# A change to a kernel

A Trainium2 kernel in Tile for eight cores. Each change is traced through the code before it is run; then its result is given, and at the end why.

## The inputs

From the reference program:

~~~python
kernel_name = 'mk_xattn_ffn_d1_seqx_r4_4917d7'
~~~

The reference program's inputs, by name, type and shape, before any split over the cores:

~~~text
x: bfloat16 [16, 256, 256]
ctx_768: bfloat16 [16, 256, 192]
L0_xattn_w_q: bfloat16 [256, 1024]
L0_xattn_w_k: bfloat16 [192, 1024]
L0_xattn_w_v: bfloat16 [192, 1024]
L0_xattn_w_o: bfloat16 [1024, 256]
L0_xattn_b_o: bfloat16 [256]
L0_ffn_router_w: bfloat16 [256, 8]
L0_ffn_router_b: bfloat16 [8]
L0_ffn_w1: bfloat16 [8, 256, 1024]
L0_ffn_b1: bfloat16 [8, 1024]
L0_ffn_w2: bfloat16 [8, 1024, 256]
L0_ffn_b2: bfloat16 [8, 256]
~~~

## The kernel

This version passes the check below. Lines that stand in the diff are not repeated here, as marked.

~~~python
import concourse.bass as bass
from concourse import mybir
from concourse.alu_op_type import AluOpType as A
from concourse.bass import IndirectOffsetOnAxis
AF = mybir.ActivationFunctionType
AX = mybir.AxisListType
BF = mybir.dt.bfloat16
F32 = mybir.dt.float32
U32 = mybir.dt.uint32
# ... lines 10 to 17 stand in the diff
        "ctx_768": (CORES, None, None),
        "L0_ffn_w1": (CORES, None, None),
        "L0_ffn_b1": (CORES, None),
        "L0_ffn_w2": (CORES, None, None),
        "L0_ffn_b2": (CORES, None),
    }
def kernel(tc, ins, outs):
    nc = tc.nc
    out = outs[0]
    V, S, P, T = nc.vector, nc.scalar, nc.gpsimd, nc.tensor
    with (
        tc.sbuf_pool(name="const", bufs=1) as cp,
        tc.sbuf_pool(name="work", bufs=2) as wp,
        tc.sbuf_pool(name="prob", bufs=3) as pp,
        tc.psum_pool(name="ps_s", bufs=2) as ps_s,
        tc.psum_pool(name="ps_o", bufs=2) as ps_o,
# ... lines 34 to 126 stand in the diff
        xT = cp.tile([128, 2, 512], BF, name="xT")
        pc = ps_m.tile([128, 1024], BF, name="pc", tag="m")
        for k in range(2):
# ... lines 130 to 337 stand in the diff
~~~

## The check

Each version is built for the chip and then run in the instruction-level simulator with its race detector on. The run must end, and the outputs must be finite and agree with the reference within bounds. A version can fail by a data race, a semaphore race, a deadlock, NaN or inf, wrong values, a read of memory that it has not written, or a refusal by the build. The simulator fills memory that was never written with NaN and refuses most reads of bytes that still belong to an earlier tile. Tile gives a tile its slot at its first write; tiles of one tag take their slots in the order in which the code first writes them, while other ready work may be reordered; a deadlock over slots is found when the kernel is built.

## Change 1, to the kernel above

~~~diff
--- before.py
+++ after.py
@@ -10,8 +10,10 @@
 CORES = ("core_a", "core_b", "hbm")
 NT = 4
 NSL = 5
-CAP = 640
+ROW = 136
 EPS = 1e-5
+BIG = 65536.0
+CR = 1.5 * 2.0 ** 30
 def input_shard_spec():
     return {
         "x": (CORES, None, None),
@@ -34,93 +36,92 @@
         tc.psum_pool(name="ps_m", bufs=2) as ps_m,
         tc.tile_pool(name="dram", bufs=1, space=bass.MemoryType.DRAM) as dp,
     ):
-        ctx = cp.tile([128, NT, 192], BF, name="ctx")
-        nc.sync.dma_start(out=ctx[:], in_=ins["ctx_768"].rearrange("b (t p) d -> p (b t) d", p=128))
-        xt = cp.tile([128, NT, 256], BF, name="xt")
-        nc.scalar.dma_start(out=xt[:], in_=ins["x"].rearrange("b (t p) d -> p (b t) d", p=128))
-        wk0 = cp.tile([128, 1024], BF, name="wk0")
-        wk1 = cp.tile([64, 1024], BF, name="wk1")
-        wv0 = cp.tile([128, 1024], BF, name="wv0")
-        wv1 = cp.tile([64, 1024], BF, name="wv1")
-        wq = cp.tile([128, 2, 1024], BF, name="wq")
-        wo = cp.tile([128, 8, 256], BF, name="wo")
-        w1 = cp.tile([128, 2, 1024], BF, name="w1")
-        w2 = cp.tile([128, 8, 256], BF, name="w2")
-        nc.sync.dma_start(out=wk0[:], in_=ins["L0_xattn_w_k"][0:128, :])
-        nc.sync.dma_start(out=wk1[:], in_=ins["L0_xattn_w_k"][128:192, :])
-        nc.scalar.dma_start(out=wq[:], in_=ins["L0_xattn_w_q"].rearrange("(k p) n -> p k n", p=128))
-        nc.sync.dma_start(out=wv0[:], in_=ins["L0_xattn_w_v"][0:128, :])
-        nc.sync.dma_start(out=wv1[:], in_=ins["L0_xattn_w_v"][128:192, :])
-        bo = cp.tile([128, 256], BF, name="bo")
-        nc.sync.dma_start(out=bo[:], in_=ins["L0_xattn_b_o"][None, :].broadcast_to([128, 256]))
-        nc.sync.dma_start(out=wo[:], in_=ins["L0_xattn_w_o"].rearrange("(k p) n -> p k n", p=128))
-        rw = cp.tile([128, 2, 8], BF, name="rw")
-        nc.sync.dma_start(out=rw[:], in_=ins["L0_ffn_router_w"].rearrange("(k p) n -> p k n", p=128))
-        rb = cp.tile([128, 8], BF, name="rb")
-        nc.sync.dma_start(out=rb[:], in_=ins["L0_ffn_router_b"][None, :].broadcast_to([128, 8]))
-        b1 = cp.tile([128, 8], BF, name="b1")
-        nc.sync.dma_start(out=b1[:], in_=ins["L0_ffn_b1"].rearrange("o (m p) -> p (o m)", p=128))
-        b2 = cp.tile([1, 256], BF, name="b2")
-        nc.sync.dma_start(out=b2[:], in_=ins["L0_ffn_b2"][:, :])
-        nc.sync.dma_start(out=w1[:], in_=ins["L0_ffn_w1"].rearrange("o (k p) n -> p (o k) n", p=128))
-        nc.sync.dma_start(out=w2[:], in_=ins["L0_ffn_w2"].rearrange("o (k p) n -> p (o k) n", p=128))
+        pid = V.partition_id()
+        S.preload_act_table_set("natural_log_exp_and_others")
+        def load(eng, name, shape, src, dt=BF):
+            t = cp.tile(shape, dt, name=name)
+            eng.dma_start(out=t[:], in_=src)
+            return t
         onesb = cp.tile([128, 128], BF, name="onesb")
         P.memset(onesb[:], 1.0)
         ident = cp.tile([128, 128], BF, name="ident")
         P.affine_select(out=ident[:], in_=onesb[:], pattern=[[-1, 128]], compare_op=A.is_equal,
                         fill=0.0, base=0, channel_multiplier=1)
-        mhalf = cp.tile([128, NT], F32, name="mhalf")
-        P.memset(mhalf[:], -0.5)
-        zero = cp.tile([128, 8192], BF, name="zero")
-        P.memset(zero[:], 0.0)
+        ctx = load(nc.sync, "ctx", [128, NT, 192], ins["ctx_768"].rearrange("b (t p) d -> p (b t) d", p=128))
+        xt = load(nc.scalar, "xt", [128, NT, 256], ins["x"].rearrange("b (t p) d -> p (b t) d", p=128))
+        wk_src = ins["L0_xattn_w_k"].rearrange("(k p) n -> p k n", p=96)
+        wv_src = ins["L0_xattn_w_v"].rearrange("(k p) n -> p k n", p=96)
+        wq_src = ins["L0_xattn_w_q"].rearrange("(k p) n -> p k n", p=128)
+        wk, wv, wq = [], [], []
+        for h in range(2):
+            c = slice(h * 512, (h + 1) * 512)
+            wk.append(load(nc.sync, f"wk{h}", [96, 2, 512], wk_src[:, :, c]))
+            wq.append(load(nc.scalar if h == 0 else nc.sync, f"wq{h}", [128, 2, 512], wq_src[:, :, c]))
+            wv.append(load(nc.sync, f"wv{h}", [96, 2, 512], wv_src[:, :, c]))
+        bo = load(nc.sync, "bo", [128, 256], ins["L0_xattn_b_o"][None, :].broadcast_to([128, 256]))
+        rw = load(nc.sync, "rw", [128, 2, 8], ins["L0_ffn_router_w"].rearrange("(k p) n -> p k n", p=128))
+        rb = load(nc.sync, "rb", [128, 8], ins["L0_ffn_router_b"][None, :].broadcast_to([128, 8]))
+        wo = load(nc.sync, "wo", [128, 8, 256], ins["L0_xattn_w_o"].rearrange("(k p) n -> p k n", p=128))
+        b1 = load(nc.sync, "b1", [128, 8], ins["L0_ffn_b1"].rearrange("o (m p) -> p (o m)", p=128))
+        b2 = load(nc.sync, "b2", [1, 256], ins["L0_ffn_b2"][:, :])
+        w1 = load(nc.sync, "w1", [128, 2, 1024], ins["L0_ffn_w1"].rearrange("o (k p) n -> p (o k) n", p=128))
+        w2 = load(nc.sync, "w2", [128, 8, 256], ins["L0_ffn_w2"].rearrange("o (k p) n -> p (o k) n", p=128))
+        def konst(name, shape, dt, pattern, base, cm):
+            t = cp.tile(shape, dt, name=name)
+            P.iota(t[:], pattern=pattern, base=base, channel_multiplier=cm, allow_small_or_imprecise_dtypes=True)
+            return t
+        identf = cp.tile([128, 128], F32, name="identf")
+        P.tensor_copy(identf[:], ident[:])
+        xb = cp.tile([128, NT, 256], F32, name="xb")
+        P.tensor_tensor(xb[:], xt[:], bo[:, None, :].broadcast_to([128, NT, 256]), A.add)
         mones = cp.tile([128, 128], BF, name="mones")
         P.memset(mones[:], -1.0)
         ntri = cp.tile([128, 128], BF, name="ntri")
         P.affine_select(out=ntri[:], in_=mones[:], pattern=[[-1, 128]], compare_op=A.is_gt,
                         fill=0.0, base=0, channel_multiplier=1)
-        iota1 = cp.tile([128, 128], BF, name="iota1")
-        P.iota(iota1[:], pattern=[[1, 128]], base=1, channel_multiplier=0, allow_small_or_imprecise_dtypes=True)
-        iota5 = cp.tile([128, NSL], F32, name="iota5")
-        P.iota(iota5[:], pattern=[[1, NSL]], base=0, channel_multiplier=0, allow_small_or_imprecise_dtypes=True)
-        thr = cp.tile([128, 4], F32, name="thr")
-        P.iota(thr[:], pattern=[[128, 4]], base=128, channel_multiplier=0, allow_small_or_imprecise_dtypes=True)
-        kinds = cp.tile([128, 32, 5], F32, name="kinds")
-        P.iota(kinds[:, :, 0:1], pattern=[[1, 32], [0, 1]], base=0, channel_multiplier=0, allow_small_or_imprecise_dtypes=True)
-        P.iota(kinds[:, :, 1:2], pattern=[[0, 32], [0, 1]], base=0, channel_multiplier=1, allow_small_or_imprecise_dtypes=True)
-        P.memset(kinds[:, :, 2:3], 1.0)
+        P.affine_select(out=ntri[:], in_=ntri[:], pattern=[[-1, 128]], compare_op=A.not_equal,
+                        fill=-BIG, base=0, channel_multiplier=1)
+        iota1 = konst("iota1", [128, 128], BF, [[1, 128]], 1, 0)
+        iotac = konst("iotac", [128, NSL], F32, [[128, NSL]], int(CR), 0)
+        kinds = cp.tile([128, 32, 2], F32, name="kinds")
+        for b in range(2):
+            P.iota(kinds[:].rearrange("p (r b j) k -> p r b j k", b=2, j=2)[:, :, b, :, 0], pattern=[[256, 8], [128, 2]],
+                   base=b * 2048 - 8192, channel_multiplier=0, allow_small_or_imprecise_dtypes=True)
+        P.iota(kinds[:, :, 1], pattern=[[0, 32]], base=0, channel_multiplier=1, allow_small_or_imprecise_dtypes=True)
         ones32 = cp.tile([128, 32], F32, name="ones32")
         P.memset(ones32[:], 1.0)
-        Yb = dp.tile([4096, 256], BF, name="Yb")
-        nc.gpsimd.dma_start(out=Yb[:].rearrange("(p f) d -> p (f d)", p=128), in_=zero[:])
-        xs = cp.tile([128, NSL, 256], BF, name="xs")
+        xs = cp.tile([128, NSL, ROW], F32, name="xs")
         P.memset(xs[:], 0.0)
         b1f = cp.tile([128, 8], F32, name="b1f")
         P.tensor_copy(b1f[:], b1[:])
-        xb = cp.tile([128, NT, 256], F32, name="xb")
-        P.tensor_tensor(xb[:], xt[:], bo[:, None, :].broadcast_to([128, NT, 256]), A.add)
-        def layernorm(src, j, st):
-            V.bn_stats(st[:, j, 0:6], src)
-        cT0 = cp.tile([128, 512], BF, name="cT0")
-        cT1 = cp.tile([64, 512], BF, name="cT1")
+        zero = cp.tile([128, 2048], BF, name="zero")
+        P.memset(zero[:], 0.0)
+        Yb = dp.tile([4096, 256], BF, name="Yb")
+        for i in range(4):
+            nc.gpsimd.dma_start(out=Yb[i * 1024:(i + 1) * 1024, :].rearrange("(p f) d -> p (f d)", p=128), in_=zero[:])
+        epst = cp.tile([128, 1], F32, name="epst")
+        P.memset(epst[:], EPS)
+        cT = cp.tile([96, 2, 512], BF, name="cT")
         pc = ps_m.tile([128, 1024], BF, name="pc", tag="m")
-        for j in range(NT):
-            T.transpose(pc[:, j * 128:(j + 1) * 128], ctx[:, j, 0:128], ident[:])
-        for j in range(NT):
-            T.transpose(pc[0:64, 512 + j * 128:512 + (j + 1) * 128], ctx[:, j, 128:192], ident[:])
-        V.tensor_copy(cT0[:], pc[:, 0:512])
-        S.copy(cT1[:], pc[0:64, 512:1024])
-        def ln_stats(src, nm):
-            st = cp.tile([128, NT, 6], F32, name="st" + nm)
-            mv = cp.tile([128, NT, 2], F32, name="mv" + nm)
+        for k in range(2):
             for j in range(NT):
-                V.bn_stats(st[:, j, :], src[:, j, :])
-                V.bn_aggr(mv[:, j, :], st[:, j, :])
-            ve = cp.tile([128, NT], F32, name="ve" + nm)
-            V.tensor_scalar(ve[:], mv[:, :, 1], EPS, None, A.add)
-            rs = cp.tile([128, NT], F32, name="rs" + nm)
-            P.tensor_tensor(rs[:], ve[:], mhalf[:], A.pow)
+                T.transpose(pc[0:96, k * 512 + j * 128:k * 512 + (j + 1) * 128], ctx[:, j, k * 96:(k + 1) * 96], ident[:])
+        S.copy(cT[:, 0, :], pc[0:96, 0:512])
+        S.copy(cT[:, 1, :], pc[0:96, 512:1024])
+        def ln_stats(src, js, nm):
+            n = len(js)
+            st = cp.tile([128, n, 6], F32, name="st" + nm)
+            mv = cp.tile([128, n, 2], F32, name="mv" + nm)
+            for i, j in enumerate(js):
+                V.bn_stats(st[:, i, :], src[:, j, :])
+            for i, j in enumerate(js):
+                V.bn_aggr(mv[:, i, :], st[:, i, :])
+            lv = cp.tile([128, n], F32, name="lv" + nm)
+            S.activation(lv[:], mv[:, :, 1], AF.Ln, bias=epst[:])
+            rs = cp.tile([128, n], F32, name="rs" + nm)
+            S.activation(rs[:], lv[:], AF.Exp, scale=-0.5)
             return mv, rs
-        mv, rs = ln_stats(xt, "1")
+        mv, rs = ln_stats(xt, range(NT), "1")
         xh = cp.tile([128, NT, 256], BF, name="xh")
         for j in range(NT):
             V.tensor_scalar(xh[:, j, :], xt[:, j, :], mv[:, j, 0:1], rs[:, j:j + 1], A.subtract, A.mult)
@@ -130,208 +131,210 @@
             for j in range(NT):
                 T.transpose(pc[:, k * 512 + j * 128:k * 512 + (j + 1) * 128], xh[:, j, k * 128:(k + 1) * 128], ident[:])
         V.tensor_copy(xT[:].rearrange("p a b -> p (a b)"), pc[:])
-        kT = cp.tile([128, 8, 512], BF, name="kT")
-        qT = cp.tile([128, 8, 512], BF, name="qT")
         vv = cp.tile([128, NT, 1024], BF, name="vv")
         aT = cp.tile([128, 8, 512], BF, name="aT")
-        def proj_qk(hp):
-            c = slice(hp * 128, (hp + 1) * 128)
-            pk = ps_m.tile([128, 512], F32, name="pk", tag="m")
-            T.matmul(pk[:], wk0[:, c], cT0[:], start=True, stop=False)
-            T.matmul(pk[:], wk1[:, c], cT1[:], start=False, stop=True)
-            V.tensor_copy(kT[:, hp, :], pk[:])
-            pq = ps_m.tile([128, 512], F32, name="pq", tag="m")
-            T.matmul(pq[:], wq[:, 0, c], xT[:, 0, :], start=True, stop=False)
-            T.matmul(pq[:], wq[:, 1, c], xT[:, 1, :], start=False, stop=True)
-            V.tensor_copy(qT[:, hp, :], pq[:])
-        def proj_v(j, half):
+        sums = cp.tile([128, 16, 256], F32, name="sums")
+        def proj_qk(b, hp):
+            h, c = hp // 4, slice((hp % 4) * 128, (hp % 4 + 1) * 128)
+            t = slice(b * 256, (b + 1) * 256)
+            pk = ps_m.tile([128, 2, 256], F32, name="pk", tag="m")
+            for k in range(2):
+                T.matmul(pk[:, 0, :], wk[h][:, k, c], cT[:, k, t], start=(k == 0), stop=(k == 1))
+            for k in range(2):
+                T.matmul(pk[:, 1, :], wq[h][:, k, c], xT[:, k, t], start=(k == 0), stop=(k == 1))
+            kq = pp.tile([128, 2, 256], BF, name="kq")
+            V.tensor_copy(kq[:], pk[:])
+            return kq
+        def proj_v(j, h):
             pv = ps_m.tile([128, 512], F32, name="pv", tag="m")
             t = slice(j * 128, (j + 1) * 128)
-            c = slice(half * 512, (half + 1) * 512)
-            T.matmul(pv[:], cT0[:, t], wv0[:, c], start=True, stop=False)
-            T.matmul(pv[:], cT1[:, t], wv1[:, c], start=False, stop=True)
-            S.copy(vv[:, j, c], pv[:])
-        def scores(hp, b):
+            for k in range(2):
+                T.matmul(pv[:], cT[:, k, t], wv[h][:, k, :], start=(k == 0), stop=(k == 1))
+            V.tensor_copy(vv[:, j, h * 512:(h + 1) * 512], pv[:])
+        def scores(kq):
             ps = ps_s.tile([128, 2, 2, 256], F32, name="ps", tag="s")
             for kt in range(2):
                 for h in range(2):
-                    T.matmul(ps[:, h, kt, :], kT[h * 64:(h + 1) * 64, hp, b * 256 + kt * 128:b * 256 + (kt + 1) * 128],
-                             qT[h * 64:(h + 1) * 64, hp, b * 256:(b + 1) * 256], start=True, stop=True)
+                    r = slice(h * 64, (h + 1) * 64)
+                    T.matmul(ps[:, h, kt, :], kq[r, 0, kt * 128:(kt + 1) * 128], kq[r, 1, :], start=True, stop=True)
             pT = pp.tile([128, 2, 2, 256], BF, name="pT")
             S.activation(pT[:].rearrange("p a b c -> p (a b c)"), ps[:].rearrange("p a b c -> p (a b c)"), AF.Exp, scale=0.125)
             return pT
-        def attnv(hp, b, pT):
+        def attnv(b, hp, pT):
             po = ps_o.tile([128, 2, 256], F32, name="po", tag="o")
+            for kt in range(2):
+                for h in range(2):
+                    T.matmul(po[h * 64:(h + 1) * 64, 1, :], onesb[:, 0:64], pT[:, h, kt, :],
+                             start=(kt == 0), stop=(kt == 1))
             for kt in range(2):
                 for h in range(2):
                     c = (2 * hp + h) * 64
                     T.matmul(po[h * 64:(h + 1) * 64, 0, :], vv[:, 2 * b + kt, c:c + 64], pT[:, h, kt, :],
                              start=(kt == 0), stop=(kt == 1))
-            for kt in range(2):
-                for h in range(2):
-                    T.matmul(po[h * 64:(h + 1) * 64, 1, :], onesb[:, 0:64], pT[:, h, kt, :],
-                             start=(kt == 0), stop=(kt == 1))
+            ls = wp.tile([128, 256], F32, name="ls")
+            S.activation(ls[:], po[:, 1, :], AF.Ln)
             rc = wp.tile([128, 256], F32, name="rc")
-            V.reciprocal(rc[:], po[:, 1, :])
+            S.activation(rc[:], ls[:], AF.Exp, scale=-1.0)
+            V.tensor_copy(sums[:, b * 8 + hp, :], po[:, 1, :])
             V.tensor_tensor(aT[:, hp, b * 256:(b + 1) * 256], po[:, 0, :], rc[:], A.mult)
-        proj_qk(0)
-        prev = None
-        for hp in range(8):
-            for b in range(2):
-                pT = scores(hp, b)
-                if hp == 0:
-                    for j in (2 * b, 2 * b + 1):
-                        proj_v(j, 0)
-                if hp == 2:
-                    for j in (2 * b, 2 * b + 1):
-                        proj_v(j, 1)
-                if b == 0 and hp < 7:
-                    proj_qk(hp + 1)
-                if prev is not None:
-                    attnv(*prev)
-                prev = (hp, b, pT)
-        attnv(*prev)
         x2 = cp.tile([128, NT, 256], F32, name="x2")
-        for j in range(NT):
+        hx = cp.tile([128, NT, ROW], F32, name="hx")
+        wc = cp.tile([128, 2, 8], F32, name="wc")
+        def router_weights():
+            pb = ps_m.tile([128, 8], F32, name="pb", tag="m")
+            for k in range(2):
+                T.matmul(pb[:], onesb[:], rw[:, k, :], start=(k == 0), stop=(k == 1))
+            wbar = cp.tile([128, 8], F32, name="wbar")
+            V.tensor_copy(wbar[:], pb[:])
+            for k in range(2):
+                V.scalar_tensor_tensor(wc[:, k, :], wbar[:], -1.0 / 256, rw[:, k, :], A.mult, A.add)
+        def w_o(j):
             pw = ps_m.tile([128, 256], F32, name="pw", tag="m")
             for hp in range(8):
                 T.matmul(pw[:], aT[:, hp, j * 128:(j + 1) * 128], wo[:, hp, :], start=(hp == 0), stop=(hp == 7))
             V.tensor_tensor(x2[:, j, :], pw[:], xb[:, j, :], A.add)
-        mv, rs = ln_stats(x2, "2")
-        hi = cp.tile([128, NT, 256], BF, name="hi")
-        lo = cp.tile([128, NT, 256], BF, name="lo")
-        for j in range(NT):
-            xl = wp.tile([128, 256], F32, name="xl")
-            V.tensor_scalar(xl[:], x2[:, j, :], mv[:, j, 0:1], rs[:, j:j + 1], A.subtract, A.mult)
-            V.tensor_copy(hi[:, j, :], xl[:])
-            V.tensor_tensor(lo[:, j, :], xl[:], hi[:, j, :], A.subtract)
-        xlT = cp.tile([128, 2, 2, 512], BF, name="xlT")
-        for i, src in enumerate((hi, lo)):
-            pc = ps_m.tile([128, 1024], BF, name="pc", tag="m")
-            for k in range(2):
-                for j in range(NT):
-                    T.transpose(pc[:, k * 512 + j * 128:k * 512 + (j + 1) * 128], src[:, j, k * 128:(k + 1) * 128], ident[:])
-            (V.tensor_copy if i == 0 else S.copy)(xlT[:, i].rearrange("p a b -> p (a b)"), pc[:])
-        pl = ps_o.tile([128, NT, 8], F32, name="pl", tag="o")
-        for j in range(NT):
-            n = 0
+        def router(b, cc, M, sm_):
+            js = (2 * b, 2 * b + 1)
+            pt = ps_m.tile([128, 2, 256], F32, name="pt", tag="m")
+            for i, j in enumerate(js):
+                for k in range(2):
+                    T.transpose(pt[:, k, i * 128:(i + 1) * 128], x2[:, j, k * 128:(k + 1) * 128], identf[:])
+            x2T = cp.tile([128, 2, 256], F32, name=f"x2T{b}")
+            S.copy(x2T[:], pt[:])
+            mv, rs = ln_stats(x2, js, f"r{b}")
+            pl = ps_o.tile([128, 2, 8], F32, name="pl", tag="o")
             for i in range(2):
                 for k in range(2):
-                    T.matmul(pl[:, j, :], xlT[:, i, k, j * 128:(j + 1) * 128], rw[:, k, :], start=(n == 0), stop=(n == 3))
-                    n += 1
-        lg = cp.tile([128, NT, 8], F32, name="lg")
-        V.tensor_tensor(lg[:], pl[:], rb[:, None, :].broadcast_to([128, NT, 8]), A.add)
-        mx = cp.tile([128, NT, 8], F32, name="mx")
-        for j in range(NT):
-            V.max(mx[:, j, :], lg[:, j, :])
-        sel = cp.tile([128, NT, 8], F32, name="sel")
-        V.tensor_tensor(sel[:], lg[:], mx[:, :, 1:2].broadcast_to([128, NT, 8]), A.is_ge)
-        dl = cp.tile([128, NT, 8], F32, name="dl")
-        V.tensor_tensor(dl[:], lg[:], mx[:, :, 0:1].broadcast_to([128, NT, 8]), A.subtract)
-        ex = cp.tile([128, NT, 8], F32, name="ex")
-        S.activation(ex[:], dl[:], AF.Exp)
-        sm = cp.tile([128, NT], F32, name="sm")
-        V.reduce_sum(sm[:], ex[:], axis=AX.X)
-        rc4 = cp.tile([128, NT], F32, name="rc4")
-        V.reciprocal(rc4[:], sm[:])
-        gt = cp.tile([128, NT, 8], F32, name="gt")
-        V.tensor_tensor(gt[:], ex[:], rc4[:, :, None].broadcast_to([128, NT, 8]), A.mult)
-        V.tensor_tensor(gt[:], gt[:], sel[:], A.mult)
-        gs = cp.tile([128, 8, NT], F32, name="gs")
-        V.scalar_tensor_tensor(gs[:].rearrange("p e j -> p j e"), sel[:], -1.0, gt[:], A.add, A.add)
-        X = dp.tile([4096, 256], BF, name="X")
-        G = cp.tile([128, 8, NT], F32, name="G")
-        with tc.collective(replica_groups=[list(range(8))], shared_outs=[G[:], X[:]], sems=2) as cc:
-            s1, s2 = cc.sems
-            n1 = cc.remote_dma_broadcast_einops(G[:], gs[:], remote_sem=s1, rearrange="R p S j -> S p R j")
-            n2 = cc.remote_dma_broadcast_einops(X[:], hi[:], remote_sem=s2, repeat="R p j f -> S (R j p) f")
-            cc.wait_inc(s1, n1, acquire=[G[:]])
-            cc.wait_inc(s2, n2, acquire=[X[:]])
-        Gf = G[:].rearrange("p r j -> p (r j)")
-        M = cp.tile([128, 32], BF, name="M")
-        V.tensor_scalar(M[:], Gf, 0.0, None, A.is_ge)
-        pp1 = ps_o.tile([128, 2, 32], F32, name="pp1", tag="o")
-        T.matmul(pp1[:, 0, :], ntri[:], M[:], start=True, stop=True)
-        T.matmul(pp1[:, 1, :], onesb[:], M[:], start=True, stop=True)
-        sc = cp.tile([128, 32], F32, name="sc")
-        V.tensor_tensor_scan(sc[:], ones32[:], pp1[:, 1, :], 0.0, A.mult, A.add)
-        pos = cp.tile([128, 32], F32, name="pos")
-        V.tensor_tensor(pos[:], sc[:], pp1[:, 0, :], A.add)
-        vm = cp.tile([128, 32], F32, name="vm")
-        V.scalar_tensor_tensor(vm[:], pos[:], CAP + 0.5, M[:], A.is_le, A.mult)
-        u = cp.tile([128, 32], F32, name="u")
-        V.tensor_tensor(u[:], pos[:], vm[:], A.mult)
-        ge = cp.tile([128, 32, 4], F32, name="ge")
-        V.tensor_tensor(ge[:], u[:, :, None].broadcast_to([128, 32, 4]), thr[:, None, :].broadcast_to([128, 32, 4]), A.is_gt)
-        aa = cp.tile([128, 32], F32, name="aa")
-        V.reduce_sum(aa[:], ge[:], axis=AX.X)
-        bb = cp.tile([128, 32], BF, name="bb")
-        V.scalar_tensor_tensor(bb[:], aa[:], -128.0, u[:], A.mult, A.add)
-        oha = cp.tile([128, 32, NSL], F32, name="oha")
-        V.tensor_tensor(oha[:], aa[:, :, None].broadcast_to([128, 32, NSL]), iota5[:, None, :].broadcast_to([128, 32, NSL]), A.is_equal)
-        ghi = cp.tile([128, 32], BF, name="ghi")
-        P.tensor_copy(ghi[:], Gf)
-        P.tensor_copy(kinds[:, :, 3:4], ghi[:, :, None])
-        P.tensor_tensor(kinds[:, :, 4:5], Gf[:, :, None], ghi[:, :, None], A.subtract)
-        rhs = cp.tile([128, 32, 5, NSL], BF, name="rhs")
-        V.tensor_tensor(rhs[:], oha[:, :, None, :].broadcast_to([128, 32, 5, NSL]),
-                        kinds[:, :, :, None].broadcast_to([128, 32, 5, NSL]), A.mult)
-        ohb = cp.tile([128, 32, 128], BF, name="ohb")
-        for c in range(4):
-            g = slice(c * 8, (c + 1) * 8)
-            V.tensor_tensor(ohb[:, g, :], iota1[:, None, :].broadcast_to([128, 8, 128]),
-                            bb[:, g, None].broadcast_to([128, 8, 128]), A.is_equal)
-        pi = ps_o.tile([128, 5, NSL], F32, name="pi", tag="o")
-        for g in range(32):
-            T.matmul(pi[:].rearrange("p a b -> p (a b)"), ohb[:, g, :], rhs[:, g].rearrange("p a b -> p (a b)"),
-                     start=(g == 0), stop=(g == 31))
-        r5 = cp.tile([128, 5, NSL], F32, name="r5")
-        V.tensor_copy(r5[:], pi[:])
-        ix = cp.tile([128, NSL], F32, name="ix")
-        V.scalar_tensor_tensor(ix[:], r5[:, 0, :], 128.0, r5[:, 1, :], A.mult, A.add)
-        V.scalar_tensor_tensor(ix[:], r5[:, 2, :], -8192.0, ix[:], A.mult, A.add)
-        idx = cp.tile([128, NSL], U32, name="idx")
-        V.tensor_scalar(idx[:], ix[:], 8192.0, None, A.add)
-        gate = cp.tile([128, NSL], F32, name="gate")
-        V.tensor_tensor(gate[:], r5[:, 3, :], r5[:, 4, :], A.add)
-        for a in range(NSL):
-            P.indirect_dma_start(out=xs[:, a, :], out_offset=None, in_=X[:, :],
-                                 in_offset=IndirectOffsetOnAxis(ap=idx[:, a:a + 1], axis=0),
-                                 bounds_check=4095, oob_is_err=False)
-        xsT = cp.tile([128, 2, 640], BF, name="xsT")
-        for a in range(NSL):
-            pc = ps_m.tile([128, 2, 128], BF, name="pcs", tag="m")
-            for k in range(2):
-                T.transpose(pc[:, k, :], xs[:, a, k * 128:(k + 1) * 128], ident[:])
-            V.tensor_copy(xsT[:, :, a * 128:(a + 1) * 128], pc[:])
-        hT = cp.tile([128, 8, 640], BF, name="hT")
-        ys = cp.tile([128, NSL, 256], BF, name="ys")
-        for lo_, hi_ in ((0, 256), (256, 640)):
-            for m in range(8):
-                ph = ps_s.tile([128, 512], F32, name="ph", tag="s")
+                    T.matmul(pl[:, i, :], x2T[:, k, i * 128:(i + 1) * 128], wc[:, k, :], start=(k == 0), stop=(k == 1))
+            lg = cp.tile([128, 2, 8], F32, name=f"lg{b}")
+            mx = cp.tile([128, 2, 8], F32, name=f"mx{b}")
+            for i in range(2):
+                V.scalar_tensor_tensor(lg[:, i, :], pl[:, i, :], rs[:, i:i + 1], rb[:], A.mult, A.add)
+            for i in range(2):
+                V.max(mx[:, i, :], lg[:, i, :])
+            sel = cp.tile([128, 8, 2], BF, name=f"sel{b}")
+            V.tensor_tensor(sel[:].rearrange("p e j -> p j e"), lg[:], mx[:, :, 1:2].broadcast_to([128, 2, 8]), A.is_ge)
+            n = cc.remote_dma_broadcast_einops(M[:], sel[:], remote_sem=sm_, rearrange="R p S j -> S p R j")
+            cc.wait_inc(sm_, n, acquire=[M[:]])
+            dl = cp.tile([128, 2, 8], F32, name=f"dl{b}")
+            V.tensor_tensor(dl[:], lg[:], mx[:, :, 0:1].broadcast_to([128, 2, 8]), A.subtract)
+            ex = cp.tile([128, 2, 8], F32, name=f"ex{b}")
+            S.activation(ex[:], dl[:], AF.Exp)
+            sm = cp.tile([128, 2], F32, name=f"sm{b}")
+            V.reduce_sum(sm[:], ex[:], axis=AX.X)
+            rc4 = cp.tile([128, 2], F32, name=f"rc4{b}")
+            V.reciprocal(rc4[:], sm[:])
+            for i, j in enumerate(js):
+                V.tensor_scalar(hx[:, j, 0:128].bitcast(BF), x2[:, j, :], mv[:, i, 0:1], rs[:, i:i + 1], A.subtract, A.mult)
+                V.tensor_scalar(hx[:, j, 128:136], ex[:, i, :], rc4[:, i:i + 1], None, A.mult)
+        X = dp.tile([4096, ROW], F32, name="X")
+        Ms = [cp.tile([128, 8, 2], BF, name=f"M{b}") for b in range(2)]
+        Yr = [cp.tile([128, 8, 2, 256], BF, name=f"Yr{b}") for b in range(2)]
+        fin = [cp.tile([128, 2, 256], BF, name=f"fin{b}") for b in range(2)]
+        every = [cp.tile([128, 8, 2, 256], BF, name=f"every{b}") for b in range(2)]
+        shared = [t[:] for t in (*Ms, X, *Yr, *every)]
+        with tc.collective(replica_groups=[list(range(8))], shared_outs=shared, sems=8) as cc:
+            def dispatch(b):
+                n = cc.remote_dma_broadcast_einops(X[b * 2048:(b + 1) * 2048, :], hx[:, 2 * b:2 * b + 2, :], remote_sem=cc.sems[2 + b],
+                                                   repeat="R p j f -> S (R j p) f")
+                cc.wait_inc(cc.sems[2 + b], n, acquire=[X[:]])
+            kq = proj_qk(0, 0)
+            prev = None
+            vjobs = {0: [(0, 0), (1, 0)], 1: [(0, 1)], 2: [(1, 1)], 4: [(2, 0)], 5: [(3, 0)], 6: [(2, 1)], 7: [(3, 1)]}
+            for i in range(16):
+                b, hp = divmod(i, 8)
+                pT = scores(kq)
+                for j, h in vjobs.get(i, ()):
+                    proj_v(j, h)
+                if i < 15:
+                    kq = proj_qk(*divmod(i + 1, 8))
+                if prev is not None:
+                    attnv(*prev)
+                prev = (b, hp, pT)
+                if i == 8:
+                    router_weights()
+                if i == 9:
+                    w_o(0)
+                if i == 10:
+                    w_o(1)
+                if i == 11:
+                    router(0, cc, Ms[0], cc.sems[0])
+                    dispatch(0)
+            attnv(*prev)
+            w_o(2)
+            w_o(3)
+            router(1, cc, Ms[1], cc.sems[1])
+            dispatch(1)
+            S.preload_act_table(AF.Gelu)
+            pp1 = ps_o.tile([128, 2, 8, 2, 2], F32, name="pp1", tag="o")
+            for b in range(2):
+                T.matmul(pp1[:, 0, :, b, :], ntri[:], Ms[b][:], start=True, stop=True)
+                T.matmul(pp1[:, 1, :, b, :], onesb[:], Ms[b][:], start=True, stop=True)
+            sc = cp.tile([128, 32], F32, name="sc")
+            V.tensor_tensor_scan(sc[:], ones32[:], pp1[:, 1].rearrange("p r b j -> p (r b j)"), 0.0, A.mult, A.add)
+            w = cp.tile([128, 32], F32, name="w")
+            V.tensor_tensor(w[:], sc[:], pp1[:, 0].rearrange("p r b j -> p (r b j)"), A.add)
+            t = cp.tile([128, 32], F32, name="t")
+            V.tensor_scalar(t[:], w[:], BIG - 64.5, CR, A.add, A.add)
+            t2 = cp.tile([128, 32], F32, name="t2")
+            V.tensor_scalar(t2[:], t[:], CR, BIG, A.subtract, A.subtract)
+            bb = cp.tile([128, 32], F32, name="bb")
+            V.tensor_tensor(bb[:], w[:], t2[:], A.subtract)
+            oha = cp.tile([128, 32, NSL], F32, name="oha")
+            V.tensor_tensor(oha[:], t[:, :, None].broadcast_to([128, 32, NSL]), iotac[:, None, :].broadcast_to([128, 32, NSL]), A.is_equal)
+            rhs = cp.tile([128, 32, 2, NSL], BF, name="rhs")
+            for k in range(2):
+                P.tensor_tensor(rhs[:, :, k, :], oha[:], kinds[:, :, k:k + 1].broadcast_to([128, 32, NSL]), A.mult)
+            ohb = cp.tile([128, 32, 128], BF, name="ohb")
+            pi = ps_o.tile([128, 2, NSL], F32, name="pi", tag="o")
+            for g in range(32):
+                V.tensor_scalar(ohb[:, g, :], iota1[:], bb[:, g:g + 1], None, A.is_equal)
+                T.matmul(pi[:], ohb[:, g, :], rhs[:, g], start=(g == 0), stop=(g == 31))
+            r5 = cp.tile([128, 2, NSL], F32, name="r5")
+            V.tensor_copy(r5[:], pi[:])
+            idx = cp.tile([128, NSL], U32, name="idx")
+            V.scalar_tensor_tensor(idx[:], r5[:, 0, :], 8192.0, r5[:, 1, :], A.add, A.add)
+            for a in range(NSL):
+                P.indirect_dma_start(out=xs[:, a, :], out_offset=None, in_=X[:, :],
+                                     in_offset=IndirectOffsetOnAxis(ap=idx[:, a:a + 1], axis=0),
+                                     bounds_check=4095, oob_is_err=False)
+            xsT = cp.tile([128, 2, 640], BF, name="xsT")
+            gate = cp.tile([128, NSL, 1], F32, name="gate")
+            for a in range(NSL):
+                pc = ps_m.tile([128, 2, 128], BF, name="pcs", tag="m")
                 for k in range(2):
-                    T.matmul(ph[:, 0:hi_ - lo_], w1[:, k, m * 128:(m + 1) * 128], xsT[:, k, lo_:hi_], start=(k == 0), stop=(k == 1))
-                S.activation(hT[:, m, lo_:hi_], ph[:, 0:hi_ - lo_], AF.Gelu, bias=b1f[:, m:m + 1])
-            for a in range(lo_ // 128, hi_ // 128):
-                py = ps_o.tile([128, 256], F32, name="py", tag="o")
-                T.matmul(py[:], onesb[0:1, :], b2[:], start=True, stop=False)
+                    T.transpose(pc[:, k, :], xs[:, a, k * 64:(k + 1) * 64].bitcast(BF), ident[:])
+                V.tensor_copy(xsT[:, :, a * 128:(a + 1) * 128], pc[:])
+                V.tensor_copy(gate[:, a, :], xs[:, a, bass.ds(pid + 128, 1)])
+            hT = cp.tile([128, 8, 640], BF, name="hT")
+            ys = cp.tile([128, NSL, 256], BF, name="ys")
+            for lo_, hi_ in ((0, 256), (256, 640)):
                 for m in range(8):
-                    T.matmul(py[:], hT[:, m, a * 128:(a + 1) * 128], w2[:, m, :], start=False, stop=(m == 7))
-                V.tensor_scalar(ys[:, a, :], py[:], gate[:, a:a + 1], None, A.mult)
-                P.indirect_dma_start(out=Yb[:, :], out_offset=IndirectOffsetOnAxis(ap=idx[:, a:a + 1], axis=0),
-                                     in_=ys[:, a, :], in_offset=None, bounds_check=4095, oob_is_err=False)
-        Yr = cp.tile([128, 8, NT, 256], BF, name="Yr")
-        fin = cp.tile([128, NT, 256], BF, name="fin")
-        every = cp.tile([128, 8, NT, 256], BF, name="every")
-        with tc.collective(replica_groups=[list(range(8))], shared_outs=[Yr[:], every[:]], sems=2) as cc:
-            s1, s2 = cc.sems
-            n1 = cc.remote_dma_broadcast_einops(Yr[:], Yb[:], remote_sem=s1, rearrange="R (S j p) f -> S p R j f", sizes={"j": NT, "p": 128})
-            cc.wait_inc(s1, n1, acquire=[Yr[:]])
-            for j in range(0, NT, 2):
+                    ph = ps_s.tile([128, 512], F32, name="ph", tag="s")
+                    for k in range(2):
+                        T.matmul(ph[:, 0:hi_ - lo_], w1[:, k, m * 128:(m + 1) * 128], xsT[:, k, lo_:hi_], start=(k == 0), stop=(k == 1))
+                    S.activation(hT[:, m, lo_:hi_], ph[:, 0:hi_ - lo_], AF.Gelu, bias=b1f[:, m:m + 1])
+                for a in range(lo_ // 128, hi_ // 128):
+                    py = ps_o.tile([128, 256], F32, name="py", tag="o")
+                    T.matmul(py[:], onesb[0:1, :], b2[:], start=True, stop=False)
+                    for m in range(8):
+                        T.matmul(py[:], hT[:, m, a * 128:(a + 1) * 128], w2[:, m, :], start=False, stop=(m == 7))
+                    V.tensor_scalar(ys[:, a, :], py[:], gate[:, a, :], None, A.mult)
+                    st = P.indirect_dma_start(out=Yb[:, :], out_offset=IndirectOffsetOnAxis(ap=idx[:, a:a + 1], axis=0),
+                                              in_=ys[:, a, :], in_offset=None, bounds_check=4095, oob_is_err=False)
+                    if a > 0:
+                        tc.declare_no_dep(st.ins, group="scatter", reason="the scatters write different rows")
+                    tc.add_to_no_dep_group("scatter", st.ins)
+            ns = [cc.remote_dma_broadcast_einops(Yr[b][:], Yb[b * 2048:(b + 1) * 2048, :], remote_sem=cc.sems[4 + b],
+                                                 rearrange="R (S j p) f -> S p R j f", sizes={"j": 2, "p": 128}) for b in range(2)]
+            for b in range(2):
+                cc.wait_inc(cc.sems[4 + b], ns[b], acquire=[Yr[b][:]])
                 pf = ps_m.tile([128, 512], F32, name="pf", tag="m")
                 for r in range(8):
-                    T.matmul(pf[:], ident[:], Yr[:, r, j:j + 2, :].rearrange("p a b -> p (a b)"), start=(r == 0), stop=(r == 7))
-                V.tensor_tensor(fin[:, j:j + 2, :].rearrange("p a b -> p (a b)"), pf[:], x2[:, j:j + 2, :].rearrange("p a b -> p (a b)"), A.add)
-            n2 = cc.remote_dma_broadcast_einops(every[:], fin[:], remote_sem=s2, repeat="R p j f -> S p R j f")
-            cc.wait_inc(s2, n2, acquire=[every[:]])
-        nc.sync.dma_start(out=out[:, :, :].flatten().rearrange("(r j p f) -> p r j f", r=8, p=128, f=256), in_=every[:])
+                    T.matmul(pf[:], ident[:], Yr[b][:, r].rearrange("p a b -> p (a b)"), start=(r == 0), stop=(r == 7))
+                V.tensor_tensor(fin[b][:].rearrange("p a b -> p (a b)"), pf[:], x2[:, 2 * b:2 * b + 2, :].rearrange("p a b -> p (a b)"), A.add)
+                n = cc.remote_dma_broadcast_einops(every[b][:], fin[b][:], remote_sem=cc.sems[6 + b], repeat="R p j f -> S p R j f")
+                cc.wait_inc(cc.sems[6 + b], n, acquire=[every[b][:]])
+                for j in range(2):
+                    (nc.sync if j == 0 else nc.scalar).dma_start(
+                        out=out[:, :, :].rearrange("(r b) (j p) f -> b j p r f", b=2, p=128)[b, j], in_=every[b][:, :, j, :])
~~~

### Trace

**Step 1. Hunks in order.**
- Constants: `CAP` goes; `ROW = 136`, `BIG = 65536.0` and `CR = 1.5 * 2.0 ** 30` arrive.
- Loads: k and v weights become two 96-partition halves each; new `identf`, `iotac`, `epst`, and `ntri` gains a diagonal; `kinds` becomes `[128, 32, 2]`; `xs` becomes F32 `[128, 5, 136]`; `zero` shrinks and four DMAs fill `Yb`.
- `ln_stats`: Ln and Exp replace pow.
- Attention: batch-outer loop, `kq` in pool `prob`, `sums` added, denominators through Ln/Exp.
- Router: fp32, per batch; `M0`, `M1` and `X` halves are sent separately.
- One collective with `sems=8` replaces two. Slots are computed by rounding. Gates travel inside `X` rows. Scatters join a no-dep group. Output goes out by batch and tile.

**Step 2. Context and projections.** `ctx[:, j, k * 96:(k + 1) * 96]` is `[128, 96]`, and its transpose fills `pc[0:96, ...]`. `cT` is `[96, 2, 512]`. Contraction row k*96+p matches `"(k p) n -> p k n", p=96`. In `pk`, the two groups are 256 fp32 columns each in one 2 KiB bank. The second `start` clears written bits but not data, as the Trainium skill's PSUM page states, and the first group is already complete. This holds.

**Step 3. Is v written before use?** At i=0 `vjobs` writes (0,0) and (1,0); `attnv(0,0)` comes at i=1. Half 1 of batch 0 is done by i=2, and `attnv(0,4)` runs at i=5. Batch 1 half 0 is done at i=5 and half 1 at i=7; `attnv(1,0)` runs at i=9. `attnv(0,7)` runs at i=8, before `w_o(0)` at i=9. The last `attnv` precedes `w_o(2)`. Every read has an earlier writer.

**Step 4. PSUM.** `ps` has two banks with bufs 2, giving four; `ps_o` and `ps_m` have two each: eight. In `scores`, h picks the row tile and `ps[:, h, ...]` picks bank h, so different row tiles write different banks. In `attnv`, h picks disjoint quadrants; the sum group ends before the value group starts in that bank. `S.activation(ls...)` and `V.tensor_copy(sums...)` both read `po` on different engines; Tile serializes same-bank pairs. `sums` is never read, which harms nothing. `pt` is F32 `[128, 2, 256]`, one bank, with F32 input and `identf`, so the transpose dtype agrees.

**Step 5. Slot deadlock?** First writes of tag `m` follow code order: pv, pk, pb, pw, pt. Each is emptied by one copy or add that needs no later `m` tile. `kq` has three slots; `kq(i+1)` is written after `scores(i)`, so at most two are live. `pT` has the current and the previous. `pl` sits between `po` tiles and is released by the `lg` operations. No cycle.

**Step 6. Router arithmetic.** `wbar` is the column sum of `rw`, from both k tiles; `wc = rw - wbar/256`. Then x2·wc equals (x2-mean)·rw, and `lg` multiplies by `rs` and adds `rb`. This is the normalized logit. `mv` and `rs` there have two entries, indexed by i, while `x2` and `hx` use j. Softmax is over all eight experts, as before. The selection applies later through the slots.

**Step 7. Rank by rounding.** `ntri[p,i]` is -1 for p>i, -65536 on the diagonal, otherwise 0; all are exact in bf16. `w` is pos-65536 for a selected token and the running count for others. At `CR` the fp32 spacing is 128. For pos=1: 1-64.5=-63.5 rounds to 0, t=CR, t2=-65536, bb=1. For pos=128: 63.5 rounds to 0, bb=128. For pos=129: 64.5 rounds to 128, bb=1. For pos=640: a=4, bb=128. For pos=641: t=CR+640, which no `iotac` entry equals, so capacity drops it. Unselected tokens have t near CR+65536 and match nothing. The half offset leaves no ties.

**Step 8. Row index.** Columns run (r b j). `kinds[...,0]` is b*2048+r*256+j*128-8192; `X` half b is `(R j p)`. These agree. Values are multiples of 128 from -8192 to -4224, at most 64 units, exact in bf16. `idx` is 8192 plus that plus p. An empty slot gives 8192, beyond 4095, so it is skipped and `xs` stays zero by its memset. Rank order r, b, j, p equals the old r, j, p order over four tiles.

**Step 9. `X` row format.** `hx[:, j, 0:128].bitcast(BF)` holds 256 bf16; columns 128 to 135 hold eight gates. `xs[:, a, k * 64:(k + 1) * 64].bitcast(BF)` gives 128 bf16. `bass.ds(pid + 128, 1)` with pid 0 to 7 reads columns 128 to 135, inside 136. The range that the builder assigns to `pid` is not printed.

**Step 10. Semaphores and remote writes.** M uses 0 and 1, X uses 2 and 3, Yr uses 4 and 5, every uses 6 and 7; each has one send and one wait, so no increment can satisfy a wrong wait. Every core sends before it waits, so no cross-core cycle appears. Could a gather read `X` half 1 early? `dispatch(0)` acquires all of `X`, but `dispatch(1)` acquires it again before the gathers in code, and gathers read `X[:, :]`, so they follow the second. The first acquire covers half 1 before arrival, but nothing reads in between. `hx` tiles 0 and 1 are not rewritten by `router(1)`.

**Step 11. Scatters.** Scatters a=1 to 4 drop mutual ordering. Ranks are unique, so each valid idx names a distinct row, and the rest are out of bounds. Zero fills precede scatter 0, and later scatters likely issue behind it on the Pool queue, past its wait. Do the `Yr` sends wait for all five scatters? The sends read `Yb` after all, and completion is not FIFO; whether the tracker keeps all group members as writers is not shown in the printed lines. A race is possible but not shown.

**Step 12. Return and output.** `Yb` half rows are (S j p); `Yr[b]` is p R j f. `fin[b]` adds `x2` tiles 2b and 2b+1. Output `(r b) (j p) f` indexed by [b, j] is p r f, matching `every[b][:, :, j, :]`.

**Step 13. Space.** The large constants come to about 151 KiB (`sums`, `Yr` and `every` 16 KiB each), and the rotating pools to about 13 KiB; well under 208 KiB.

**Step 14. Forecast.** Arithmetic, layouts and order close. The riskiest new access is the `Yb` read behind unordered scatters; distinct `idx` rows close the scatter-to-scatter part, and the dependency of the sends remains with the builder. A pass is expected, with a data race as the next likeliest result.

Verdict before the run: it passes the check (chance of passing: 75 in 100).

### Result

The version passed the check.

## Why change 1 passed

A near version produced NaN or inf:

~~~text
concourse.bass_interp.WorkerFailure: Worker process crashed during simulation: 3 (exit code 1)
Worker 3 raised bass_rust.NonfiniteError: hx_233 has 6 nan elements, 0.008616727941176471%
~~~

From that version to this one:

~~~diff
--- before.py
+++ after.py
@@ -11,5 +11,5 @@
 NT = 4
 NSL = 5
-ROW = 272
+ROW = 136
 EPS = 1e-5
 BIG = 65536.0
@@ -91,5 +91,5 @@
         ones32 = cp.tile([128, 32], F32, name="ones32")
         P.memset(ones32[:], 1.0)
-        xs = cp.tile([128, NSL, ROW], BF, name="xs")
+        xs = cp.tile([128, NSL, ROW], F32, name="xs")
         P.memset(xs[:], 0.0)
         b1f = cp.tile([128, 8], F32, name="b1f")
@@ -179,5 +179,5 @@
             V.tensor_tensor(aT[:, hp, b * 256:(b + 1) * 256], po[:, 0, :], rc[:], A.mult)
         x2 = cp.tile([128, NT, 256], F32, name="x2")
-        hx = cp.tile([128, NT, ROW], BF, name="hx")
+        hx = cp.tile([128, NT, ROW], F32, name="hx")
         wc = cp.tile([128, 2, 8], F32, name="wc")
         def router_weights():
@@ -226,7 +226,7 @@
             V.reciprocal(rc4[:], sm[:])
             for i, j in enumerate(js):
-                V.tensor_scalar(hx[:, j, 0:256], x2[:, j, :], mv[:, i, 0:1], rs[:, i:i + 1], A.subtract, A.mult)
-                V.tensor_scalar(hx[:, j, 256:272].bitcast(F32), ex[:, i, :], rc4[:, i:i + 1], None, A.mult)
-        X = dp.tile([4096, ROW], BF, name="X")
+                V.tensor_scalar(hx[:, j, 0:128].bitcast(BF), x2[:, j, :], mv[:, i, 0:1], rs[:, i:i + 1], A.subtract, A.mult)
+                V.tensor_scalar(hx[:, j, 128:136], ex[:, i, :], rc4[:, i:i + 1], None, A.mult)
+        X = dp.tile([4096, ROW], F32, name="X")
         Ms = [cp.tile([128, 8, 2], BF, name=f"M{b}") for b in range(2)]
         Yr = [cp.tile([128, 8, 2, 256], BF, name=f"Yr{b}") for b in range(2)]
@@ -304,7 +304,7 @@
                 pc = ps_m.tile([128, 2, 128], BF, name="pcs", tag="m")
                 for k in range(2):
-                    T.transpose(pc[:, k, :], xs[:, a, k * 128:(k + 1) * 128], ident[:])
+                    T.transpose(pc[:, k, :], xs[:, a, k * 64:(k + 1) * 64].bitcast(BF), ident[:])
                 V.tensor_copy(xsT[:, :, a * 128:(a + 1) * 128], pc[:])
-                V.tensor_copy(gate[:, a, :], xs[:, a, 256:272].bitcast(F32)[:, bass.ds(pid, 1)])
+                V.tensor_copy(gate[:, a, :], xs[:, a, bass.ds(pid + 128, 1)])
             hT = cp.tile([128, 8, 640], BF, name="hT")
             ys = cp.tile([128, NSL, 256], BF, name="ys")
~~~

The place where the near version broke is the dtype under which `hx` carries mixed data. The code packs 256 bf16 activations and eight fp32 gates per row. The passing line is `hx = cp.tile([128, NT, ROW], F32, name="hx")`, with activations written through `hx[:, j, 0:128].bitcast(BF)` and gates directly into `hx[:, j, 128:136]`.

In the near version the tile is BF and the gates enter through `.bitcast(F32)`. Any bf16 view then splits each gate into two halves. The low half is arbitrary mantissa bits; where its eight exponent bits are all ones and its fraction is nonzero, it is a bf16 NaN.

The message fits: 6 of 69632 is 0.0086167%, and 128 × 2 × 272 = 69632 is exactly the two-tile slice that `dispatch` sends. It holds 2048 gates, so about 8 NaN-like low halves are expected by chance.

With an F32 view, each gate is one finite number. A packed pair takes its exponent from one finite bf16 activation, so it is finite too. The message agrees with the rule: data is checked for finiteness under the dtype of the view through which it is read, and the send reads `hx` without a bitcast. The bytes moved are sound in both versions; harm on a chip from the BF form is unlikely (not run).

The trace in hindsight. The forecast was right. Steps 7 to 9 hold: slot rounding, row index and row layout all recount correctly.



Step 9 checked the packed offsets but never asked whether the packed bits are finite under the dtype of `hx`, the risk that stopped the near version. Step 14 instead named the `Yb` read behind the scatters as riskiest.

Two doubts rested on unprinted builder behaviour: the range of `pid` in step 9 and whether the sends wait for all five scatters in step 11. The run reported neither an error nor a race there, which settles them for the simulator only.

To carry over. When a change packs two dtypes into one tile by `bitcast`, check that every element is finite in the dtype of the view through which each send or other instruction reads it; an fp32 value split into bf16 halves can show a NaN although its bytes are right.
